# Gathered table matrix times x, plus x, per batch

A Trainium2 kernel in raw Bass, and a series of changes to it. Each change is traced through the code, then its result is given.

For each of 32 batches the kernel gathers one 512 by 512 table matrix by token, multiplies it with x and adds x. SP and Scalar each load half of the partition quadrants into four slots of `t_in` and `x_in`, and four DMAs of 16 make the `LOADED` count of 64. Vector transposes 32 by 32 blocks into the single buffer `t_t`; Scalar copies high parts of table and x, and Vector and Pool subtract them to get the low parts, in two alternating sets. The Tensor engine accumulates three products per tile into `y_sum`, and Vector adds x into `y_out` for the stores. Semaphores that only grow, counted per DMA for loads and stores and per half batch (`PAIRS`) or per tile (`TILES`) between the engines, order the hand-overs of the batches.

## The reference

~~~python
import numpy as np
import jax
import jax.numpy as jnp
def _softmax(x, axis=-1):
    return jax.nn.softmax(x, axis=axis)
def _gelu(x):
    return jax.nn.gelu(x, approximate=True)
def _silu(x):
    return jax.nn.silu(x)
def _sigmoid(x):
    return jax.nn.sigmoid(x)
def _layernorm(x, axis=-1, eps=1e-05):
    m = jnp.mean(x, axis=axis, keepdims=True)
    v = jnp.var(x, axis=axis, keepdims=True)
    return (x - m) / jnp.sqrt(v + eps)
def _scatter_add(tgt, idx, src, axis=0):
    return tgt.at[idx].add(src)
def _segment_sum(src, seg, n):
    return jax.ops.segment_sum(src, seg, n)
kernel_name = 'mk_cond_resid_d1_seqx_r2_9d988c'
def setup_inputs(seed: int=0):
    np.random.seed(seed)
    _w = jnp.asarray
    def _rec_inputs():
        import jax
        import jax.numpy as jnp
        _rk = jax.random.key(seed)
        x = -0.0001546 + 1 * jax.random.normal(jax.random.fold_in(_rk, 1), (32, 512, 512), jnp.float32)
        _lenS = 512 - jax.random.randint(jax.random.fold_in(_rk, 7), (32,), 0, max(1, 512 // 4) + 1, jnp.int32)
        _lenS2 = 512 - jax.random.randint(jax.random.fold_in(_rk, 8), (32,), 0, max(1, 512 // 4) + 1, jnp.int32)
        itok_B_1_98 = jax.random.randint(jax.random.fold_in(_rk, 11), (32,), 1, 99, jnp.int32)
        return (x, itok_B_1_98)
    x, itok_B_1_98 = _rec_inputs()
    def _L0_cond_setup():
        import jax, jax.numpy as jnp
        import numpy as np
        B = 128
        D = 512
        K = 100
        key = jax.random.key(seed)
        kx, kt, ks = jax.random.split(key, 3)
        x = jax.random.normal(kx, (B, D, D), dtype=jnp.float32)
        T = jax.random.normal(kt, (K, D, D), dtype=jnp.float32)
        fwd_steps = jax.random.randint(ks, (B,), 1, K + 1, dtype=jnp.int64)
        return {'x': x, 'fwd_steps': fwd_steps, 'T': T}
    _L0_cond_all = _L0_cond_setup()
    _L0_cond_in = {k: v for k, v in _L0_cond_all.items() if k in ('T',)}
    del _L0_cond_all
    return {'x': x, 'itok_B_1_98': itok_B_1_98, 'L0_cond_T': _L0_cond_in['T']}
def reference(x, itok_B_1_98, L0_cond_T):
    import jax
    import jax.numpy as jnp
    def _L0_cond_ref(x, fwd_steps, T):
        import jax, jax.numpy as jnp
        import numpy as np
        B = 128
        D = 512
        K = 100
        Tb = T[fwd_steps - 1]
        return jnp.einsum('bij,bjk->bik', Tb, x)
    x = x + _L0_cond_ref(x, itok_B_1_98, L0_cond_T)
    return x
_drawn_inputs = setup_inputs
def setup_inputs(seed=0):
    import zlib
    import numpy as np
    out = dict(_drawn_inputs(seed))
    spreads = {}
    factors = {}
    for name, (base, spread) in spreads.items():
        noise = np.random.default_rng([zlib.crc32(name.encode()), seed]).standard_normal(out[name].shape)
        drawn = base * np.exp(spread * noise) if base else spread * noise
        out[name] = jnp.asarray(drawn.astype(out[name].dtype))
    for name, factor in factors.items():
        out[name] = (out[name] * factor).astype(out[name].dtype)
    return out
~~~

## The kernel

This version passes the check below.

~~~python
import concourse.bass as bass
from concourse import mybir
from contextlib import ExitStack
P = 128
BLOCK = 32
QUADS = P // BLOCK
SLOTS = 4
CUTS = 2
PAIR = 2
SP_QUADS, ACT_QUADS = (0, 1), (2, 3)
def gathered_matmul_residual(nc: bass.Bass, x: bass.AP, itok: bass.AP, table: bass.AP, out: bass.AP):
    fp32 = mybir.dt.float32
    fp32r = mybir.dt.float32r
    int32 = mybir.dt.int32
    ALU = mybir.AluOpType
    B, D, N = x.shape
    K = table.shape[0]
    TILES = D // P
    PAIRS = TILES // PAIR
    ROWS = D // BLOCK
    COLS = D // QUADS
    LOOPS = B // SLOTS
    LOADED = 16 * QUADS
    assert D % P == 0 and N * 4 == 2048 and TILES == QUADS and B % SLOTS == 0 and SLOTS % CUTS == 0 and LOOPS > 1
    x_quads = x.rearrange("b (a c r) n -> b a r c n", a=QUADS, r=BLOCK)
    out_quads = out.rearrange("b (a c r) n -> b a r c n", a=QUADS, r=BLOCK)
    table_quads = table.rearrange("k (i s) (a j) -> k a s i j", s=BLOCK, a=QUADS)
    with ExitStack() as ctx:
        def sb(name, shape, dt):
            return ctx.enter_context(nc.sbuf_tensor(name, shape, dt))
        def sem(name):
            return ctx.enter_context(nc.semaphore(name))
        x_in = [sb(f"x_in{s}", [P, TILES, N], fp32) for s in range(SLOTS)]
        t_in = [sb(f"t_in{s}", [P, ROWS, COLS], fp32) for s in range(SLOTS)]
        y_out = [sb(f"y_out{s}", [P, TILES, N], fp32) for s in range(SLOTS)]
        t_t = sb("t_t", [P, TILES, D], fp32)
        x_high = [sb(f"x_high{s}", [P, TILES, N], fp32r) for s in range(CUTS)]
        x_low = [sb(f"x_low{s}", [P, TILES, N], fp32r) for s in range(CUTS)]
        t_high = [sb(f"t_high{s}", [P, TILES, D], fp32r) for s in range(CUTS)]
        t_low = [sb(f"t_low{s}", [P, TILES, D], fp32r) for s in range(CUTS)]
        token = sb("token", [1, B], int32)
        shifted = sb("shifted", [1, B], fp32)
        wrap = sb("wrap", [1, B], fp32)
        wrapped = sb("wrapped", [1, B], fp32)
        row = sb("row", [1, B], int32)
        y_sum = [ctx.enter_context(nc.psum_tensor(f"y_sum{s}", [P, TILES, N], fp32)) for s in range(CUTS)]
        token_loaded = sem("token_loaded")
        shifted_ready = sem("shifted_ready")
        wrap_ready = sem("wrap_ready")
        wrapped_ready = sem("wrapped_ready")
        row_ready = sem("row_ready")
        x_loaded = [sem(f"x_loaded{s}") for s in range(SLOTS)]
        t_loaded = [sem(f"t_loaded{s}") for s in range(SLOTS)]
        y_stored = [sem(f"y_stored{s}") for s in range(SLOTS)]
        t_t_ready = sem("t_t_ready")
        t_high_ready = sem("t_high_ready")
        t_low_ready = sem("t_low_ready")
        x_high_ready = sem("x_high_ready")
        x_low_ready = sem("x_low_ready")
        product_ready = sem("product_ready")
        y_ready = sem("y_ready")
        block = ctx.enter_context(nc.Block())
        def load_x(queue, quads, b, s):
            for a in quads:
                queue.dma_start(x_in[s][a * BLOCK:(a + 1) * BLOCK], x_quads[b, a]).then_inc(x_loaded[s], 16)
        def rows_of(queue, g):
            _, matrices = nc.values_load_multi_w_load_instructions(
                row[0:1, bass.ds(g * SLOTS, SLOTS)], engines=(queue.engine,), min_val=0, max_val=K - 1)
            return matrices
        def load_t(queue, quads, k, s):
            for a in quads:
                queue.dma_start(t_in[s][a * BLOCK:(a + 1) * BLOCK], table_quads[k, a]).then_inc(t_loaded[s], 16)
        def store_y(queue, quads, b, s):
            for a in quads:
                queue.dma_start(out_quads[b, a], y_out[s][a * BLOCK:(a + 1) * BLOCK]).then_inc(y_stored[s], 16)
        def first_loads(queue, quads):
            load_x(queue, quads, 0, 0)
            queue.wait_ge(row_ready, 1)
            matrices = rows_of(queue, 0)
            load_t(queue, quads, matrices[0], 0)
            return matrices
        def more_first_loads(queue, quads, s, matrices):
            load_t(queue, quads, matrices[s], s)
            load_x(queue, quads, s, s)
        def reload_t(queue, quads, r, s, matrices):
            queue.wait_ge(t_t_ready, (r + 1) * PAIRS)
            load_t(queue, quads, matrices[s], s)
        def store_and_reload_x(queue, quads, r, s, reload):
            queue.wait_ge(y_ready, (r + 1 + CUTS) * TILES)
            store_y(queue, quads, r, s)
            if reload:
                load_x(queue, quads, r + SLOTS, s)
        def store_last(queue, quads):
            for m in range(TILES):
                queue.wait_ge(y_ready, (B - 1 + CUTS) * TILES + m + 1)
                for a in quads:
                    queue.dma_start(out_quads[B - 1, a][:, m], y_out[SLOTS - 1][a * BLOCK:(a + 1) * BLOCK, m]
                                    ).then_inc(y_stored[SLOTS - 1], 16)
        @block.sync
        def _(sp):
            sp.dma_start(token[:], itok.rearrange("(o b) -> o b", o=1)).then_inc(token_loaded, 16)
            matrices = first_loads(sp, SP_QUADS)
            for s in range(1, SLOTS):
                more_first_loads(sp, SP_QUADS, s, matrices)
            with sp.Fori(0, LOOPS - 1) as g:
                matrices = rows_of(sp, g + 1)
                for s in range(SLOTS):
                    reload_t(sp, SP_QUADS, g * SLOTS + s, s, matrices)
                    store_and_reload_x(sp, SP_QUADS, g * SLOTS + s, s, True)
            for s in range(SLOTS - 1):
                store_and_reload_x(sp, SP_QUADS, B - SLOTS + s, s, False)
            store_last(sp, SP_QUADS)
            for s in range(SLOTS - 1):
                sp.wait_ge(y_stored[s], LOADED * (1 + LOOPS))
            sp.wait_ge(y_stored[SLOTS - 1], LOADED * (LOOPS + TILES))
        @block.tensor
        def _(pe):
            def multiply(m, c, cut):
                low, high = [t[cut][:, c, m * P:(m + 1) * P] for t in (t_low, t_high)]
                bank = y_sum[cut][:, m]
                nc.tensor.matmul(bank, low, x_high[cut][:, c], start=(c == 0), stop=False)
                nc.tensor.matmul(bank, high, x_low[cut][:, c], start=False, stop=False)
                return nc.tensor.matmul(bank, high, x_high[cut][:, c], start=False, stop=(c == TILES - 1))
            def multiply_batch(r, cut):
                for c in range(TILES):
                    if c % PAIR == 0:
                        pe.wait_ge(t_low_ready, r * PAIRS + c // PAIR + 1)
                        pe.wait_ge(x_low_ready, r * PAIRS + c // PAIR + 1)
                    for m in range(TILES):
                        if c == 0 and m % PAIR == 0:
                            pe.wait_ge(y_ready, r * TILES + m + PAIR)
                        last = multiply(m, c, cut)
                        if c == TILES - 1:
                            last.then_inc(product_ready, 1)
            with pe.Fori(0, LOOPS - 1) as g:
                for s in range(SLOTS):
                    multiply_batch(g * SLOTS + s, s % CUTS)
            for s in range(SLOTS - 1):
                multiply_batch(B - SLOTS + s, s % CUTS)
            pe.wait_ge(t_low_ready, B * PAIRS)
            pe.wait_ge(x_low_ready, B * PAIRS)
            pe.wait_ge(y_ready, B * TILES)
            for m in range(TILES):
                for c in range(TILES):
                    last = multiply(m, c, (B - 1) % CUTS)
                last.then_inc(product_ready, 1)
        @block.scalar
        def _(act):
            def cut_high(g, s, between=lambda: None):
                def of_t(h):
                    tiles = slice(h * PAIR, (h + 1) * PAIR)
                    act.wait_ge(t_t_ready, (g * SLOTS + s) * PAIRS + h + 1)
                    nc.scalar.copy(t_high[s % CUTS][:, tiles], t_t[:, tiles]).then_inc(t_high_ready, 1)
                of_t(0)
                act.wait_ge(x_loaded[s], LOADED * (g + 1))
                for h in range(PAIRS):
                    tiles = slice(h * PAIR, (h + 1) * PAIR)
                    nc.scalar.copy(x_high[s % CUTS][:, tiles], x_in[s][:, tiles]).then_inc(x_high_ready, 1)
                between()
                for h in range(1, PAIRS):
                    of_t(h)
            matrices = first_loads(act, ACT_QUADS)
            cut_high(0, 0, lambda: more_first_loads(act, ACT_QUADS, 1, matrices))
            cut_high(0, 1, lambda: more_first_loads(act, ACT_QUADS, 2, matrices))
            more_first_loads(act, ACT_QUADS, 3, matrices)
            with act.Fori(0, LOOPS - 1) as g:
                matrices = rows_of(act, g + 1)
                for s in range(SLOTS):
                    r = g * SLOTS + s
                    act.wait_ge(product_ready, (r + 1) * TILES)
                    cut_high(g + (s + CUTS) // SLOTS, (s + CUTS) % SLOTS,
                             lambda: reload_t(act, ACT_QUADS, r, s, matrices))
                    store_and_reload_x(act, ACT_QUADS, r, s, True)
            for s in range(SLOTS - 1):
                if s + CUTS < SLOTS:
                    act.wait_ge(product_ready, (B - SLOTS + s + 1) * TILES)
                    cut_high(LOOPS - 1, s + CUTS)
                store_and_reload_x(act, ACT_QUADS, B - SLOTS + s, s, False)
            store_last(act, ACT_QUADS)
        @block.gpsimd
        def _(pool):
            def cut_low_x(b, s):
                for h in range(PAIRS):
                    tiles = slice(h * PAIR, (h + 1) * PAIR)
                    pool.wait_ge(x_high_ready, b * PAIRS + h + 1)
                    nc.gpsimd.tensor_tensor(x_low[s % CUTS][:, tiles], x_in[s][:, tiles],
                                            x_high[s % CUTS][:, tiles].bitcast(fp32), ALU.subtract).then_inc(x_low_ready, 1)
            with pool.Fori(0, LOOPS) as g:
                for s in range(SLOTS):
                    cut_low_x(g * SLOTS + s, s)
        @block.vector
        def _(dve):
            dve.sem_inc(y_ready, CUTS * TILES)
            for s in range(SLOTS):
                dve.sem_inc(y_stored[s], LOADED)
            dve.wait_ge(token_loaded, 16)
            nc.vector.tensor_scalar(shifted[:], token[:], -1.0, None, ALU.add).then_inc(shifted_ready, 1)
            dve.wait_ge(shifted_ready, 1)
            nc.vector.tensor_scalar(wrap[:], shifted[:], 0.0, float(K), ALU.is_lt, ALU.mult).then_inc(wrap_ready, 1)
            dve.wait_ge(wrap_ready, 1)
            nc.vector.tensor_tensor(wrapped[:], shifted[:], wrap[:], ALU.add).then_inc(wrapped_ready, 1)
            dve.wait_ge(wrapped_ready, 1)
            nc.vector.tensor_scalar(row[:], wrapped[:], 0.0, float(K - 1), ALU.max, ALU.min).then_inc(row_ready, 1)
            def transpose(b, s, h, overwrites=True):
                if overwrites:
                    dve.wait_ge(t_low_ready, (b - 1) * PAIRS + h + 1)
                for c in range(h * PAIR, (h + 1) * PAIR):
                    last = nc.vector.transpose(
                        t_t[:, c].rearrange("p (m a s) -> p a m s", a=QUADS, s=BLOCK),
                        t_in[s][:, :, c * BLOCK:(c + 1) * BLOCK].rearrange("p (a m) r -> p a m r", a=QUADS))
                last.then_inc(t_t_ready, 1)
            def cut_low_t(b, s, h):
                tiles = slice(h * PAIR, (h + 1) * PAIR)
                dve.wait_ge(t_high_ready, b * PAIRS + h + 1)
                nc.vector.tensor_tensor(t_low[s % CUTS][:, tiles], t_t[:, tiles],
                                        t_high[s % CUTS][:, tiles].bitcast(fp32), ALU.subtract).then_inc(t_low_ready, 1)
            def add_x(r, s, m, tiles):
                dve.wait_ge(product_ready, r * TILES + m + tiles)
                nc.vector.tensor_tensor(y_out[s][:, m:m + tiles], y_sum[s % CUTS][:, m:m + tiles],
                                        x_in[s][:, m:m + tiles], ALU.add).then_inc(y_ready, tiles)
            def step(g, s, ahead):
                r = g * SLOTS + s
                b, b_g, b_s = r + CUTS, g + (s + CUTS) // SLOTS, (s + CUTS) % SLOTS
                if ahead:
                    dve.wait_ge(t_loaded[b_s], LOADED * (b_g + 1))
                for h in range(PAIRS):
                    if ahead:
                        transpose(b, b_s, h)
                    if h == 0:
                        dve.wait_ge(y_stored[s], LOADED * (g + 1))
                    add_x(r, s, h * PAIR, PAIR)
                    if ahead:
                        cut_low_t(b, b_s, h)
            for s in range(CUTS):
                dve.wait_ge(t_loaded[s], LOADED)
                for h in range(PAIRS):
                    transpose(s, s, h, overwrites=s > 0)
                for h in range(PAIRS):
                    cut_low_t(s, s, h)
            with dve.Fori(0, LOOPS - 1) as g:
                for s in range(SLOTS):
                    step(g, s, True)
            for s in range(SLOTS - 1):
                step(LOOPS - 1, s, s + CUTS < SLOTS)
            dve.wait_ge(y_stored[SLOTS - 1], LOADED * LOOPS)
            for m in range(TILES):
                add_x(B - 1, SLOTS - 1, m, 1)
_INS = ["x", "itok_B_1_98", "L0_cond_T"]
def kernel(**inputs):
    import numpy as _np
    import concourse.bacc as _bacc
    from concourse import mybir as _mybir
    from concourse.bass_utils import run_bass_kernel_spmd as _run
    nc = _bacc.Bacc("TRN2", target_bir_lowering=False, num_devices=1)
    arrays, args = {}, []
    for name in _INS:
        a = _np.ascontiguousarray(inputs[name])
        arrays[f"in_{name}"] = a
        args.append(nc.dram_tensor(f"in_{name}", a.shape, _mybir.dt.from_np(a.dtype), kind="ExternalInput").ap())
    out = nc.dram_tensor("out", inputs["x"].shape, _mybir.dt.float32, kind="ExternalOutput").ap()
    gathered_matmul_residual(nc, *args, out)
    return _run(nc, [arrays], core_ids=[0]).results[0]["out"]
~~~

## The check

Each version is built for the chip and then run in the instruction-level simulator with its race detector on. The run must end, and the outputs must be finite and agree with the reference within bounds. A version can fail by a data race (a PSUM bank conflict among them), a semaphore race, a deadlock, NaN or inf, wrong values, a read of memory that it has not written, or a refusal by the build. The simulator fills memory that was never written with NaN and refuses most reads of bytes that still belong to an earlier tile.

## Change 1, to the kernel above

~~~diff
--- before.py
+++ after.py
@@ -63,11 +63,8 @@
         def load_x(queue, quads, b, s):
             for a in quads:
                 queue.dma_start(x_in[s][a * BLOCK:(a + 1) * BLOCK], x_quads[b, a]).then_inc(x_loaded[s], 16)
-        def rows_of(queue, g):
-            _, matrices = nc.values_load_multi_w_load_instructions(
-                row[0:1, bass.ds(g * SLOTS, SLOTS)], engines=(queue.engine,), min_val=0, max_val=K - 1)
-            return matrices
-        def load_t(queue, quads, k, s):
+        def load_t(queue, quads, b, s):
+            k = queue.value_load(row[0:1, bass.ds(b, 1)], min_val=0, max_val=K - 1)
             for a in quads:
                 queue.dma_start(t_in[s][a * BLOCK:(a + 1) * BLOCK], table_quads[k, a]).then_inc(t_loaded[s], 16)
         def store_y(queue, quads, b, s):
@@ -76,15 +73,13 @@
         def first_loads(queue, quads):
             load_x(queue, quads, 0, 0)
             queue.wait_ge(row_ready, 1)
-            matrices = rows_of(queue, 0)
-            load_t(queue, quads, matrices[0], 0)
-            return matrices
-        def more_first_loads(queue, quads, s, matrices):
-            load_t(queue, quads, matrices[s], s)
-            load_x(queue, quads, s, s)
-        def reload_t(queue, quads, r, s, matrices):
+            load_t(queue, quads, 0, 0)
+            for s in range(1, SLOTS):
+                load_x(queue, quads, s, s)
+                load_t(queue, quads, s, s)
+        def reload_t(queue, quads, r, s):
             queue.wait_ge(t_t_ready, (r + 1) * PAIRS)
-            load_t(queue, quads, matrices[s], s)
+            load_t(queue, quads, r + SLOTS, s)
         def store_and_reload_x(queue, quads, r, s, reload):
             queue.wait_ge(y_ready, (r + 1 + CUTS) * TILES)
             store_y(queue, quads, r, s)
@@ -99,13 +94,10 @@
         @block.sync
         def _(sp):
             sp.dma_start(token[:], itok.rearrange("(o b) -> o b", o=1)).then_inc(token_loaded, 16)
-            matrices = first_loads(sp, SP_QUADS)
-            for s in range(1, SLOTS):
-                more_first_loads(sp, SP_QUADS, s, matrices)
+            first_loads(sp, SP_QUADS)
             with sp.Fori(0, LOOPS - 1) as g:
-                matrices = rows_of(sp, g + 1)
-                for s in range(SLOTS):
-                    reload_t(sp, SP_QUADS, g * SLOTS + s, s, matrices)
+                for s in range(SLOTS):
+                    reload_t(sp, SP_QUADS, g * SLOTS + s, s)
                     store_and_reload_x(sp, SP_QUADS, g * SLOTS + s, s, True)
             for s in range(SLOTS - 1):
                 store_and_reload_x(sp, SP_QUADS, B - SLOTS + s, s, False)
@@ -146,35 +138,29 @@
                 last.then_inc(product_ready, 1)
         @block.scalar
         def _(act):
-            def cut_high(g, s, between=lambda: None):
-                def of_t(h):
+            def cut_high(g, s):
+                for h in range(PAIRS):
                     tiles = slice(h * PAIR, (h + 1) * PAIR)
                     act.wait_ge(t_t_ready, (g * SLOTS + s) * PAIRS + h + 1)
                     nc.scalar.copy(t_high[s % CUTS][:, tiles], t_t[:, tiles]).then_inc(t_high_ready, 1)
-                of_t(0)
-                act.wait_ge(x_loaded[s], LOADED * (g + 1))
-                for h in range(PAIRS):
-                    tiles = slice(h * PAIR, (h + 1) * PAIR)
+                    if h == 0:
+                        act.wait_ge(x_loaded[s], LOADED * (g + 1))
                     nc.scalar.copy(x_high[s % CUTS][:, tiles], x_in[s][:, tiles]).then_inc(x_high_ready, 1)
-                between()
-                for h in range(1, PAIRS):
-                    of_t(h)
-            matrices = first_loads(act, ACT_QUADS)
-            cut_high(0, 0, lambda: more_first_loads(act, ACT_QUADS, 1, matrices))
-            cut_high(0, 1, lambda: more_first_loads(act, ACT_QUADS, 2, matrices))
-            more_first_loads(act, ACT_QUADS, 3, matrices)
+            def cut_high_over(r, g, s):
+                act.wait_ge(product_ready, (r + 1) * TILES)
+                cut_high(g, s)
+            first_loads(act, ACT_QUADS)
+            for s in range(CUTS):
+                cut_high(0, s)
             with act.Fori(0, LOOPS - 1) as g:
-                matrices = rows_of(act, g + 1)
                 for s in range(SLOTS):
                     r = g * SLOTS + s
-                    act.wait_ge(product_ready, (r + 1) * TILES)
-                    cut_high(g + (s + CUTS) // SLOTS, (s + CUTS) % SLOTS,
-                             lambda: reload_t(act, ACT_QUADS, r, s, matrices))
+                    reload_t(act, ACT_QUADS, r, s)
+                    cut_high_over(r, g + (s + CUTS) // SLOTS, (s + CUTS) % SLOTS)
                     store_and_reload_x(act, ACT_QUADS, r, s, True)
             for s in range(SLOTS - 1):
                 if s + CUTS < SLOTS:
-                    act.wait_ge(product_ready, (B - SLOTS + s + 1) * TILES)
-                    cut_high(LOOPS - 1, s + CUTS)
+                    cut_high_over(B - SLOTS + s, LOOPS - 1, s + CUTS)
                 store_and_reload_x(act, ACT_QUADS, B - SLOTS + s, s, False)
             store_last(act, ACT_QUADS)
         @block.gpsimd
@@ -201,9 +187,7 @@
             nc.vector.tensor_tensor(wrapped[:], shifted[:], wrap[:], ALU.add).then_inc(wrapped_ready, 1)
             dve.wait_ge(wrapped_ready, 1)
             nc.vector.tensor_scalar(row[:], wrapped[:], 0.0, float(K - 1), ALU.max, ALU.min).then_inc(row_ready, 1)
-            def transpose(b, s, h, overwrites=True):
-                if overwrites:
-                    dve.wait_ge(t_low_ready, (b - 1) * PAIRS + h + 1)
+            def transpose(s, h):
                 for c in range(h * PAIR, (h + 1) * PAIR):
                     last = nc.vector.transpose(
                         t_t[:, c].rearrange("p (m a s) -> p a m s", a=QUADS, s=BLOCK),
@@ -225,7 +209,7 @@
                     dve.wait_ge(t_loaded[b_s], LOADED * (b_g + 1))
                 for h in range(PAIRS):
                     if ahead:
-                        transpose(b, b_s, h)
+                        transpose(b_s, h)
                     if h == 0:
                         dve.wait_ge(y_stored[s], LOADED * (g + 1))
                     add_x(r, s, h * PAIR, PAIR)
@@ -234,7 +218,7 @@
             for s in range(CUTS):
                 dve.wait_ge(t_loaded[s], LOADED)
                 for h in range(PAIRS):
-                    transpose(s, s, h, overwrites=s > 0)
+                    transpose(s, h)
                 for h in range(PAIRS):
                     cut_low_t(s, s, h)
             with dve.Fori(0, LOOPS - 1) as g:
~~~

The change reads each table row index with `value_load` just before its loads, reorders the first loads and the Scalar copies in `cut_high`, and removes the `t_low_ready` wait from `transpose`. Two things are to be checked: whether every read of `t_t` for one batch is ordered before `transpose` writes the next batch there, and whether the reordered waits in `cut_high` and `reload_t` can all be met.

The Vector prologue runs both halves of `transpose` for slot 0, both halves of `cut_low_t`, and then slot 1. `cut_low_t(0, 0, 0)` reads `t_t[:, 0:2]`, and slot 1's first `transpose` writes `t_t[:, 0]` of the same single buffer. Scalar's reads of batch 0 are ordered, because `dve.wait_ge(t_high_ready, b * PAIRS + h + 1)` reaches 2 only after both copies. Vector's own subtraction signals `t_low_ready`, but between it and that write Vector waits only for `t_high_ready` 2 and `t_loaded[1]` 64, and neither follows from the subtraction.

The Trainium skill's page "VectorE: DVE Perf Modes" says the DRAIN between Vector operations is no data-visibility fence. The write is therefore unordered against the read, which is a data race. For two consecutive Vector operations that page measures stale data only for a read behind a write, so here the check's ordering rule is what is broken.

The first loads wait only for `row_ready` 1. `cut_high` needs `t_t_ready` 1 to 4 and `x_loaded` 64, and `reload_t` at `r` 0 needs 2. The Vector prologue supplies the `t_t_ready` counts and the first loads supply `x_loaded`, so nothing stalls ahead of the race.

Verdict: it fails with a data race.

Result: the version failed with a data race.

~~~text
RaceCondition: Single-core race (core 0)
WRITE(t_t) without proper synchronization with prior op READ(t_t) which is DVE instruction #9, but this WRITE is only synchronized with DVE instructions through #8.
Prior Instruction I-1399 : DVE TensorTensor wait:S[t_high_ready]>=1 out=[dt.float32r@t_low0_set:[[2048, 128], [1, 1024]]] in=[dt.float32@t_t_set:[[2048, 128], [1, 1024]], dt.float32@t_high0_set:[[2048, 128], [1, 1024]]] op=AluOpType.subtract  update:S[t_low_ready]++1
Current Instruction I-1403 : DVE StreamTranspose wait:S[t_loaded1]>=64 out=[dt.float32@t_t_set:[[2048, 128], [32, 4], [128, 4], [1, 32]]] in=[dt.float32@t_in1_set:[[2048, 128], [128, 16], [1, 32]]] 
~~~

## Change 2, to the kernel above

~~~diff
--- before.py
+++ after.py
@@ -63,11 +63,8 @@
         def load_x(queue, quads, b, s):
             for a in quads:
                 queue.dma_start(x_in[s][a * BLOCK:(a + 1) * BLOCK], x_quads[b, a]).then_inc(x_loaded[s], 16)
-        def rows_of(queue, g):
-            _, matrices = nc.values_load_multi_w_load_instructions(
-                row[0:1, bass.ds(g * SLOTS, SLOTS)], engines=(queue.engine,), min_val=0, max_val=K - 1)
-            return matrices
-        def load_t(queue, quads, k, s):
+        def load_t(queue, quads, b, s):
+            k = queue.value_load(row[0:1, bass.ds(b, 1)], min_val=0, max_val=K - 1)
             for a in quads:
                 queue.dma_start(t_in[s][a * BLOCK:(a + 1) * BLOCK], table_quads[k, a]).then_inc(t_loaded[s], 16)
         def store_y(queue, quads, b, s):
@@ -76,15 +73,13 @@
         def first_loads(queue, quads):
             load_x(queue, quads, 0, 0)
             queue.wait_ge(row_ready, 1)
-            matrices = rows_of(queue, 0)
-            load_t(queue, quads, matrices[0], 0)
-            return matrices
-        def more_first_loads(queue, quads, s, matrices):
-            load_t(queue, quads, matrices[s], s)
-            load_x(queue, quads, s, s)
-        def reload_t(queue, quads, r, s, matrices):
+            load_t(queue, quads, 0, 0)
+            for s in range(1, SLOTS):
+                load_x(queue, quads, s, s)
+                load_t(queue, quads, s, s)
+        def reload_t(queue, quads, r, s):
             queue.wait_ge(t_t_ready, (r + 1) * PAIRS)
-            load_t(queue, quads, matrices[s], s)
+            load_t(queue, quads, r + SLOTS, s)
         def store_and_reload_x(queue, quads, r, s, reload):
             queue.wait_ge(y_ready, (r + 1 + CUTS) * TILES)
             store_y(queue, quads, r, s)
@@ -99,13 +94,10 @@
         @block.sync
         def _(sp):
             sp.dma_start(token[:], itok.rearrange("(o b) -> o b", o=1)).then_inc(token_loaded, 16)
-            matrices = first_loads(sp, SP_QUADS)
-            for s in range(1, SLOTS):
-                more_first_loads(sp, SP_QUADS, s, matrices)
+            first_loads(sp, SP_QUADS)
             with sp.Fori(0, LOOPS - 1) as g:
-                matrices = rows_of(sp, g + 1)
-                for s in range(SLOTS):
-                    reload_t(sp, SP_QUADS, g * SLOTS + s, s, matrices)
+                for s in range(SLOTS):
+                    reload_t(sp, SP_QUADS, g * SLOTS + s, s)
                     store_and_reload_x(sp, SP_QUADS, g * SLOTS + s, s, True)
             for s in range(SLOTS - 1):
                 store_and_reload_x(sp, SP_QUADS, B - SLOTS + s, s, False)
@@ -146,35 +138,29 @@
                 last.then_inc(product_ready, 1)
         @block.scalar
         def _(act):
-            def cut_high(g, s, between=lambda: None):
-                def of_t(h):
+            def cut_high(g, s):
+                for h in range(PAIRS):
                     tiles = slice(h * PAIR, (h + 1) * PAIR)
                     act.wait_ge(t_t_ready, (g * SLOTS + s) * PAIRS + h + 1)
                     nc.scalar.copy(t_high[s % CUTS][:, tiles], t_t[:, tiles]).then_inc(t_high_ready, 1)
-                of_t(0)
-                act.wait_ge(x_loaded[s], LOADED * (g + 1))
-                for h in range(PAIRS):
-                    tiles = slice(h * PAIR, (h + 1) * PAIR)
+                    if h == 0:
+                        act.wait_ge(x_loaded[s], LOADED * (g + 1))
                     nc.scalar.copy(x_high[s % CUTS][:, tiles], x_in[s][:, tiles]).then_inc(x_high_ready, 1)
-                between()
-                for h in range(1, PAIRS):
-                    of_t(h)
-            matrices = first_loads(act, ACT_QUADS)
-            cut_high(0, 0, lambda: more_first_loads(act, ACT_QUADS, 1, matrices))
-            cut_high(0, 1, lambda: more_first_loads(act, ACT_QUADS, 2, matrices))
-            more_first_loads(act, ACT_QUADS, 3, matrices)
+            def cut_high_over(r, g, s):
+                act.wait_ge(product_ready, (r + 1) * TILES)
+                cut_high(g, s)
+            first_loads(act, ACT_QUADS)
+            for s in range(CUTS):
+                cut_high(0, s)
             with act.Fori(0, LOOPS - 1) as g:
-                matrices = rows_of(act, g + 1)
                 for s in range(SLOTS):
                     r = g * SLOTS + s
-                    act.wait_ge(product_ready, (r + 1) * TILES)
-                    cut_high(g + (s + CUTS) // SLOTS, (s + CUTS) % SLOTS,
-                             lambda: reload_t(act, ACT_QUADS, r, s, matrices))
+                    reload_t(act, ACT_QUADS, r, s)
+                    cut_high_over(r, g + (s + CUTS) // SLOTS, (s + CUTS) % SLOTS)
                     store_and_reload_x(act, ACT_QUADS, r, s, True)
             for s in range(SLOTS - 1):
                 if s + CUTS < SLOTS:
-                    act.wait_ge(product_ready, (B - SLOTS + s + 1) * TILES)
-                    cut_high(LOOPS - 1, s + CUTS)
+                    cut_high_over(B - SLOTS + s, LOOPS - 1, s + CUTS)
                 store_and_reload_x(act, ACT_QUADS, B - SLOTS + s, s, False)
             store_last(act, ACT_QUADS)
         @block.gpsimd
~~~

The change replaces the grouped row-index loads with one `value_load` per table load, issues all first loads together, and alternates the `t_high` and `x_high` copies in `cut_high`. Two things are to be checked: whether the waits of `cut_high`, `transpose` and `cut_low_t` can all be met in the new Scalar order, and whether `load_t` indexes `row` with the batch that slot `s` receives next.

Scalar's `first_loads` waits only for `row_ready`, which Vector raises from the token alone. Batch 0's transposes have `overwrites=False` and need `t_loaded[0]` 64, four DMAs of 16, so `t_t_ready` reaches 2 without Scalar's copies. `cut_high(0, 0)` then gives `t_high_ready` 1 and 2, `cut_low_t` gives `t_low_ready` 1 and 2, and batch 1's transposes follow.

In the loop `product_ready` (r + 1)\*4 rests on cuts of batch r, made two steps before or ahead of the loop. Vector runs `transpose` half 0 of batch r + 2 before `add_x` and `cut_low_t`, which gives Scalar `t_t_ready` 2(r + 2) + 1. Scalar's first `t_high` copy comes before its wait for half 1, so Vector passes `cut_low_t` and transposes half 1. Every wait points to earlier work.

The first loads use `b` equal to `s`, 0 to 3. `reload_t` passes `r + SLOTS`, the batch `load_x` puts into slot `s`, and the largest r, 27, gives 31, the last entry of `row`. Its wait for `t_t_ready` (r + 1)\*2 means batch r has been read from `t_in[s]`.

Verdict: it passes the check.

Result: the version passed the check.

## Change 3, on top of change 2

~~~diff
--- before.py
+++ after.py
@@ -187,19 +187,19 @@
             nc.vector.tensor_tensor(wrapped[:], shifted[:], wrap[:], ALU.add).then_inc(wrapped_ready, 1)
             dve.wait_ge(wrapped_ready, 1)
             nc.vector.tensor_scalar(row[:], wrapped[:], 0.0, float(K - 1), ALU.max, ALU.min).then_inc(row_ready, 1)
-            def transpose(b, s, h, overwrites=True):
+            def transpose(b, s, c, tiles, overwrites=True):
                 if overwrites:
-                    dve.wait_ge(t_low_ready, (b - 1) * PAIRS + h + 1)
-                for c in range(h * PAIR, (h + 1) * PAIR):
-                    last = nc.vector.transpose(
+                    dve.wait_ge(t_low_ready, (b - 1) * TILES + c + tiles)
+                for c in range(c, c + tiles):
+                    nc.vector.transpose(
                         t_t[:, c].rearrange("p (m a s) -> p a m s", a=QUADS, s=BLOCK),
-                        t_in[s][:, :, c * BLOCK:(c + 1) * BLOCK].rearrange("p (a m) r -> p a m r", a=QUADS))
-                last.then_inc(t_t_ready, 1)
-            def cut_low_t(b, s, h):
-                tiles = slice(h * PAIR, (h + 1) * PAIR)
-                dve.wait_ge(t_high_ready, b * PAIRS + h + 1)
-                nc.vector.tensor_tensor(t_low[s % CUTS][:, tiles], t_t[:, tiles],
-                                        t_high[s % CUTS][:, tiles].bitcast(fp32), ALU.subtract).then_inc(t_low_ready, 1)
+                        t_in[s][:, :, c * BLOCK:(c + 1) * BLOCK].rearrange("p (a m) r -> p a m r", a=QUADS)
+                    ).then_inc(t_t_ready, 1)
+            def cut_low_t(b, s, c, tiles):
+                dve.wait_ge(t_high_ready, b * TILES + c + tiles)
+                nc.vector.tensor_tensor(t_low[s % CUTS][:, c:c + tiles], t_t[:, c:c + tiles],
+                                        t_high[s % CUTS][:, c:c + tiles].bitcast(fp32), ALU.subtract
+                                        ).then_inc(t_low_ready, tiles)
             def add_x(r, s, m, tiles):
                 dve.wait_ge(product_ready, r * TILES + m + tiles)
                 nc.vector.tensor_tensor(y_out[s][:, m:m + tiles], y_sum[s % CUTS][:, m:m + tiles],
@@ -209,20 +209,25 @@
                 b, b_g, b_s = r + CUTS, g + (s + CUTS) // SLOTS, (s + CUTS) % SLOTS
                 if ahead:
                     dve.wait_ge(t_loaded[b_s], LOADED * (b_g + 1))
-                for h in range(PAIRS):
+                for c in range(0, TILES, PAIR):
                     if ahead:
-                        transpose(b, b_s, h)
-                    if h == 0:
+                        transpose(b, b_s, c, PAIR)
+                    if c == 0:
                         dve.wait_ge(y_stored[s], LOADED * (g + 1))
-                    add_x(r, s, h * PAIR, PAIR)
+                    add_x(r, s, c, PAIR)
                     if ahead:
-                        cut_low_t(b, b_s, h)
-            for s in range(CUTS):
-                dve.wait_ge(t_loaded[s], LOADED)
-                for h in range(PAIRS):
-                    transpose(s, s, h, overwrites=s > 0)
-                for h in range(PAIRS):
-                    cut_low_t(s, s, h)
+                        cut_low_t(b, b_s, c, PAIR)
+            dve.wait_ge(t_loaded[0], LOADED)
+            for c in range(TILES):
+                transpose(0, 0, c, 1, overwrites=False)
+                if c > 0:
+                    cut_low_t(0, 0, c - 1, 1)
+            cut_low_t(0, 0, TILES - 1, 1)
+            dve.wait_ge(t_loaded[1], LOADED)
+            for c in range(0, TILES, PAIR):
+                transpose(1, 1, c, PAIR)
+            for c in range(0, TILES, PAIR):
+                cut_low_t(1, 1, c, PAIR)
             with dve.Fori(0, LOOPS - 1) as g:
                 for s in range(SLOTS):
                     step(g, s, True)
~~~

The change makes Vector's `transpose` and `cut_low_t` count `t_t_ready`, `t_low_ready` and `t_high_ready` per tile, and works batch 0 one tile at a time. Two things are to be checked: whether the increments `cut_high` makes to `t_high_ready` match the counts `cut_low_t` waits for, and whether the thresholds on `t_t_ready` and `t_low_ready` in `cut_high`, `reload_t` and `multiply_batch` imply the tiles are written.

`cut_high` still adds 1 to `t_high_ready` per copy, two per batch, while `cut_low_t` now waits for `b * TILES + c + tiles`, four per batch. `cut_low_t(1, 1, 2, PAIR)` needs 8. Scalar stands at 6 after cutting batch 2, inside `store_and_reload_x` waiting for `y_ready` 12, and `y_ready` stays at 8 because `add_x` of batch 0 lies behind that subtraction. That circle would be a deadlock.

`t_t_ready` now grows by 1 per tile, but `cut_high` still waits for `h + 1` in batch 0 and copies two tiles. At 1 only tile 0 is signalled, and the copy reads tiles 0 and 1. At 2 the second copy reads tiles 2 and 3. Vector writes tile 3 only after `cut_low_t(0, 0, 1, 1)`, which waits for `t_high_ready` 2, the end of that very copy. `reload_t` at 2 and `multiply_batch` at `t_low_ready` 1 are early too.

Scalar therefore reads bytes of `t_t` that no instruction has written. This happens in the first `cut_high`, before Vector reaches the wait for 8.

Verdict: it reads memory that it has not written, or goes out of bounds.

Result: the version read memory that it had not written, or went out of bounds.

~~~text
RuntimeError: Attempt to read data for sbuf tensor t_t (id: 18) accessed memory that's partially uninitialized
~~~
